# First version: raw-Bass software pipeline for the chunked test-time-training attention layer and the quantised SwiGLU block, with hand-placed semaphores and per-engine loops

A Trainium2 kernel in raw Bass, reviewed for correctness before it was run.

## The reference

~~~python
import numpy as np
import jax
import jax.numpy as jnp
def _softmax(x, axis=-1):
    return jax.nn.softmax(x, axis=axis)
def _gelu(x):
    return jax.nn.gelu(x, approximate=True)
def _silu(x):
    return jax.nn.silu(x)
def _sigmoid(x):
    return jax.nn.sigmoid(x)
def _layernorm(x, axis=-1, eps=1e-05):
    m = jnp.mean(x, axis=axis, keepdims=True)
    v = jnp.var(x, axis=axis, keepdims=True)
    return (x - m) / jnp.sqrt(v + eps)
def _scatter_add(tgt, idx, src, axis=0):
    return tgt.at[idx].add(src)
def _segment_sum(src, seg, n):
    return jax.ops.segment_sum(src, seg, n)
kernel_name = 'mk_sandwich_d1_jaxref_r8_a57384'
def setup_inputs(seed: int=0):
    np.random.seed(seed)
    _w = jnp.asarray
    def _L0_attn_setup():
        import jax, jax.numpy as jnp
        import numpy as np
        B, S, D = (8, 256, 128)
        key = jax.random.key(seed)
        k1, k2, k3, k4 = jax.random.split(key, 4)
        x = jax.random.normal(k1, (B, S, D), dtype=jnp.float32)
        W0 = jax.random.normal(k2, (D, D), dtype=jnp.float32) / jnp.sqrt(jnp.float32(D))
        Wkv = jax.random.normal(k3, (2 * D, D), dtype=jnp.float32) / jnp.sqrt(jnp.float32(D))
        bkv = jax.random.normal(k4, (2 * D,), dtype=jnp.float32) * 0.01
        eta = jnp.float32(0.1)
        return {'x': x, 'W0': W0, 'Wkv': Wkv, 'bkv': bkv, 'eta': eta}
    _L0_attn_in = _L0_attn_setup()
    def _L0_ffn_setup():
        import jax, jax.numpy as jnp
        import numpy as np
        DIM = 128
        HIDDEN = 384
        SCALE = 1.0 / 127.0
        def _dequant(w_int, dtype):
            return w_int.astype(dtype) * jnp.asarray(SCALE, dtype)
        key = jax.random.key(seed)
        k_x, k_g, k_u, k_d = jax.random.split(key, 4)
        x = jax.random.normal(k_x, (4, 256, DIM), dtype=jnp.float32)
        w_gate = jax.random.randint(k_g, (HIDDEN, DIM), -127, 128, dtype=jnp.int32)
        w_up = jax.random.randint(k_u, (HIDDEN, DIM), -127, 128, dtype=jnp.int32)
        w_down = jax.random.randint(k_d, (DIM, HIDDEN), -127, 128, dtype=jnp.int32)
        return {'x': x, 'w_gate': w_gate, 'w_up': w_up, 'w_down': w_down}
    _L0_ffn_in = _L0_ffn_setup()
    _d = {'L0_attn_x': _L0_attn_in['x'], 'L0_attn_W0': _L0_attn_in['W0'], 'L0_attn_Wkv': _L0_attn_in['Wkv'], 'L0_attn_bkv': _L0_attn_in['bkv'], 'L0_attn_eta': _L0_attn_in['eta'], 'L0_ffn_w_gate': _L0_ffn_in['w_gate'], 'L0_ffn_w_up': _L0_ffn_in['w_up'], 'L0_ffn_w_down': _L0_ffn_in['w_down']}
    _x0 = _d['L0_attn_x']
    _d['L0_attn_x'] = jax.random.normal(jax.random.fold_in(jax.random.key(seed), 1), (16, 256, 128), dtype=_x0.dtype)
    del _x0
    return _d
def reference(L0_attn_x, L0_attn_W0, L0_attn_Wkv, L0_attn_bkv, L0_attn_eta, L0_ffn_w_gate, L0_ffn_w_up, L0_ffn_w_down):
    def _L0_attn_ref(x, W0, Wkv, bkv, eta):
        import jax, jax.numpy as jnp
        import numpy as np
        B, S, D = (8, 256, 128)
        b, s, d = x.shape
        v = jnp.einsum('bsd,ed->bse', x, Wkv[d:, :]) + bkv[d:]
        scale = 2.0 / (b * d)
        def step(W, inp):
            xt, vt = inp
            y = xt @ W.T
            err = y - vt
            gW = scale * (err.T @ xt)
            return (W - eta * gW, y)
        xs = jnp.swapaxes(x, 0, 1)
        vs = jnp.swapaxes(v, 0, 1)
        _, ys = jax.lax.scan(step, W0, (xs, vs))
        return jnp.swapaxes(ys, 0, 1)
    def _L0_ffn_ref(x, w_gate, w_up, w_down):
        import jax, jax.numpy as jnp
        import numpy as np
        DIM = 128
        HIDDEN = 384
        SCALE = 1.0 / 127.0
        def _dequant(w_int, dtype):
            return w_int.astype(dtype) * jnp.asarray(SCALE, dtype)
        wg = _dequant(w_gate, x.dtype)
        wu = _dequant(w_up, x.dtype)
        wd = _dequant(w_down, x.dtype)
        gate = jnp.einsum('bsd,hd->bsh', x, wg)
        up = jnp.einsum('bsd,hd->bsh', x, wu)
        h = jax.nn.silu(gate) * up
        return jnp.einsum('bsh,dh->bsd', h, wd)
    x = L0_attn_x
    x = x + _layernorm(_L0_attn_ref(_layernorm(x, axis=-1), L0_attn_W0, L0_attn_Wkv, L0_attn_bkv, L0_attn_eta), axis=-1)
    x = x + _layernorm(_L0_ffn_ref(_layernorm(x, axis=-1), L0_ffn_w_gate, L0_ffn_w_up, L0_ffn_w_down), axis=-1)
    return x
_drawn_inputs = setup_inputs
def setup_inputs(seed=0):
    import zlib
    import numpy as np
    out = dict(_drawn_inputs(seed))
    spreads = {}
    factors = {'L0_attn_bkv': 64.0}
    for name, (base, spread) in spreads.items():
        noise = np.random.default_rng([zlib.crc32(name.encode()), seed]).standard_normal(out[name].shape)
        drawn = base * np.exp(spread * noise) if base else spread * noise
        out[name] = jnp.asarray(drawn.astype(out[name].dtype))
    for name, factor in factors.items():
        out[name] = (out[name] * factor).astype(out[name].dtype)
    return out
~~~

## The kernel

A first version; none has passed the check yet.

The kernel turns the 256-step scan into 32 chunks of 8 tokens by 16 batches. In each chunk it solves the triangular system for the errors through `(I+A)(I+A²)(I+A⁴)`, then updates the transposed weights `UT` once. Output centring is folded into the weights, so the later layer norms need only a mean square. The feed-forward part keeps integer gate and up weights in float32r and splits its activations into high and low parts. Five engine programs handle chunks in groups of two, all but `sync` with a static prologue, a rolled loop of three steps per trip and a static epilogue.

~~~python
from contextlib import ExitStack
import concourse.bass as bass
from concourse import mybir
F32 = mybir.dt.float32
F32R = mybir.dt.float32r
I32 = mybir.dt.int32
ALU = mybir.AluOpType
ACT = mybir.ActivationFunctionType
AX_X = mybir.AxisListType.X
def ttt_swiglu_kernel(nc, x, w0, wkv, bkv, eta, w_gate, w_up, w_down, out):
    BATCH, SEQ, D = x.shape
    HIDDEN = w_gate.shape[0]
    P = 128
    assert D == P and P % BATCH == 0 and HIDDEN % P == 0
    TS = P // BATCH
    CHUNKS = SEQ // TS
    GC = 2
    GROUPS = CHUNKS // GC
    HT = HIDDEN // P
    RING = 3
    assert TS == 8 and HT == 3 and CHUNKS % GC == 0
    EPS = 1e-5
    QSCALE = 1.0 / 127.0
    INV_SQRT_D = float(D) ** -0.5
    NSQ_COLS = P - 2 * BATCH
    MSQ_AT = 2 * BATCH
    HALF = P // 2
    LOADS = [(0, GC), (GC, 4 * GC), (4 * GC, CHUNKS)]
    with ExitStack() as ctx:
        def sb(name, shape, dt=F32):
            return ctx.enter_context(nc.sbuf_tensor(name, shape, dt))
        def psum(name, shape):
            return ctx.enter_context(nc.psum_tensor(name, shape, F32))
        def sem(name):
            return ctx.enter_context(nc.semaphore(name))
        X = sb("X", [P, CHUNKS, D])
        mean_var = sb("mean_var", [P, RING, GC, 2])
        neg_mean = sb("neg_mean", [P, CHUNKS])
        neg_mean_scaled = sb("neg_mean_scaled", [P, CHUNKS])
        rstd1 = sb("rstd1", [P, CHUNKS])
        shift1 = sb("shift1", [P, CHUNKS])
        raw_stats = sb("raw_stats", [P, RING, GC, 6])
        ident = sb("ident", [P, P])
        center = sb("center", [P, P])
        mask_m = sb("mask_m", [P, GC, P])
        mask_n = sb("mask_n", [P, GC, P])
        eps_col = sb("eps_col", [P, GC])
        neg_half = sb("neg_half", [P, GC])
        eta_col = sb("eta_col", [P, 1])
        neg_c = sb("neg_c", [P, 1])
        w0_rows = sb("w0_rows", [P, D])
        wv_rows = sb("wv_rows", [P, D])
        bias = sb("bias", [P, D])
        bias_mean = sb("bias_mean", [P, 1])
        bias_hi = sb("bias_hi", [P, D], F32R)
        bias_lo = sb("bias_lo", [P, D], F32R)
        bias_parts = sb("bias_parts", [P, D], F32R)
        half_ones = sb("half_ones", [P, P], F32R)
        half_ones_f = sb("half_ones_f", [P, P])
        UT = sb("UT", [P, D])
        WvT = sb("WvT", [P, D])
        gate_i = sb("gate_i", [P, HT, D], I32)
        up_i = sb("up_i", [P, HT, D], I32)
        down_i = sb("down_i", [P, HIDDEN], I32)
        gate_f = sb("gate_f", [P, HT, D])
        up_f = sb("up_f", [P, HT, D])
        down_f = sb("down_f", [P, HIDDEN])
        gateT = sb("gateT", [P, HT, P], F32R)
        upT = sb("upT", [P, HT, P], F32R)
        downT = sb("downT", [P, HT, D])
        xn = [sb(f"xn{k}", [P, GC, D]) for k in range(RING)]
        XT = [sb(f"XT{k}", [P, GC, P]) for k in range(RING)]
        TT = [sb(f"TT{k}", [P, GC, P]) for k in range(RING)]
        M = sb("M", [P, GC, P])
        N = sb("N", [P, GC, P])
        Nsq = sb("Nsq", [P, GC, P])
        Qs = sb("Qs", [P, GC, HALF])
        R = sb("R", [P, D])
        E = sb("E", [P, D])
        y = [sb(f"y{k}", [P, GC, D]) for k in range(RING)]
        xn3 = sb("xn3", [P, GC, D])
        x3hi = sb("x3hi", [P, GC * P], F32R)
        x3lo = sb("x3lo", [P, GC * P], F32R)
        silu = [sb(f"silu{t}", [P, GC * P]) for t in range(HT)]
        h = [sb(f"h{t}", [P, GC, P]) for t in range(HT)]
        squares = {i: sb(f"squares{i}", [P, GC, D]) for i in (2, 3, 4)}
        var1 = [sb(f"var1_{k}", [P, GC]) for k in range(RING)]
        meansq = {i: [sb(f"meansq{i}_{k}", [P, GC]) for k in range(RING)] for i in (2, 3, 4)}
        meansq_eps = {i: [sb(f"meansq_eps{i}_{k}", [P, GC]) for k in range(RING)] for i in (2, 3, 4)}
        rstd = {i: [sb(f"rstd{i}_{k}", [P, GC]) for k in range(RING)] for i in (2, 3, 4)}
        ps_tgn = psum("ps_tgn", [P, 4, P])
        ps_pq = psum("ps_pq", [P, 4, P])
        ps_chain = psum("ps_chain", [P, 4, P])
        ps_y = [psum(f"ps_y{j}", [P, 4, P]) for j in range(GC)]
        ps_gate = psum("ps_gate", [P, 4, P])
        ps_up = psum("ps_up", [P, 4, P])
        ps_down = psum("ps_down", [P, 4, P])
        x_loaded = [sem(f"x_loaded{i}") for i in range(len(LOADS))]
        attn_params_loaded = sem("attn_params_loaded")
        ffn_params_loaded = sem("ffn_params_loaded")
        stored = sem("stored")
        consts = sem("consts")
        scaled = sem("scaled")
        setup_psum = sem("setup_psum")
        u_updated = sem("u_updated")
        wv_ready = sem("wv_ready")
        ffn_psum = sem("ffn_psum")
        ffn_float = sem("ffn_float")
        ffn_ready = sem("ffn_ready")
        raw_done, mean_done = sem("raw_done"), sem("mean_done")
        neg_mean_done = sem("neg_mean_done")
        var1_done, rstd1_done, shift1_done = sem("var1_done"), sem("rstd1_done"), sem("shift1_done")
        xn_done = sem("xn_done")
        xt_psum, xt_done = sem("xt_psum"), sem("xt_done")
        gram_psum, m_done, n_done = sem("gram_psum"), sem("m_done"), sem("n_done")
        nsq_psum, nsq_done = sem("nsq_psum"), sem("nsq_done")
        im_done = sem("im_done")
        p_psum, p_added = sem("p_psum"), sem("p_added")
        q_psum, q_done = sem("q_psum"), sem("q_done")
        qq_psum, t_done = sem("qq_psum"), sem("t_done")
        r_psum, r_done = sem("r_psum"), sem("r_done")
        e_psum, e_done = sem("e_psum"), sem("e_done")
        du_psum = sem("du_psum")
        y_psum, y_done = sem("y_psum"), sem("y_done")
        sq_done = {i: sem(f"sq{i}_done") for i in (2, 3, 4)}
        sq_eps_done = {i: sem(f"sq{i}_eps_done") for i in (2, 3, 4)}
        rstd_done = {i: sem(f"rstd{i}_done") for i in (2, 3, 4)}
        x2_done, xn3_done = sem("x2_done"), sem("xn3_done")
        xn3_psum, x3hi_done, x3lo_done = sem("xn3_psum"), sem("x3hi_done"), sem("x3lo_done")
        gate_psum, up_psum = sem("gate_psum"), sem("up_psum")
        silu_done, h_done = sem("silu_done"), sem("h_done")
        down_psum = sem("down_psum")
        out_done = sem("out_done")
        def has(b, off):
            return not isinstance(b, int) or 0 <= b + off < GROUPS
        def at(b, value):
            return isinstance(b, int) and b == value
        def reached(eng, semaphore, value):
            if not isinstance(value, int) or value > 0:
                eng.wait_ge(semaphore, value)
        def run_steps(eng, step, ahead, behind):
            first_full, last_full = behind, GROUPS - 1 - ahead
            rounds = (last_full - first_full + 1) // RING
            for b in range(-ahead, first_full):
                step(b, b % RING)
            with eng.Fori(0, rounds) as i:
                for s in range(RING):
                    step(i * RING + (first_full + s), (first_full + s) % RING)
            for b in range(first_full + RING * rounds, GROUPS + behind):
                step(b, b % RING)
        x_rows = x.rearrange("b (n t) d -> t b n d", t=TS)
        out_rows = out.rearrange("b (n t) d -> t b n d", t=TS)
        block = ctx.enter_context(nc.Block())
        @block.sync
        def _(sp):
            def load_x(i):
                first, end = LOADS[i]
                for t in range(TS):
                    sp.dma_start(X[BATCH * t:BATCH * (t + 1), first:end, :],
                                 x_rows[t, :, first:end, :]).then_inc(x_loaded[i], 16)
            load_x(0)
            sp.dma_start(eta_col[:], eta.partition_broadcast(P)).then_inc(attn_params_loaded, 16)
            sp.dma_start(w0_rows[:], w0).then_inc(attn_params_loaded, 16)
            sp.dma_start(wv_rows[:], wkv[D:2 * D, :]).then_inc(attn_params_loaded, 16)
            sp.dma_start(bias[:], bkv[0, D:2 * D].partition_broadcast(P)).then_inc(attn_params_loaded, 16)
            load_x(1)
            sp.dma_start(gate_i[:], w_gate.rearrange("(t p) d -> p t d", p=P)).then_inc(ffn_params_loaded, 16)
            sp.dma_start(up_i[:], w_up.rearrange("(t p) d -> p t d", p=P)).then_inc(ffn_params_loaded, 16)
            sp.dma_start(down_i[:], w_down).then_inc(ffn_params_loaded, 16)
            load_x(2)
            with sp.Fori(0, GROUPS) as g:
                sp.wait_ge(out_done, g * GC + GC)
                for t in range(TS):
                    sp.dma_start(out_rows[t, :, bass.ds(g * GC, GC), :],
                                 X[BATCH * t:BATCH * (t + 1), bass.ds(g * GC, GC), :]).then_inc(stored, 16)
            sp.wait_ge(stored, 16 * TS * GROUPS)
        @block.gpsimd
        def _(pool):
            g = nc.gpsimd
            g.memset(ident[:], 0.0).then_inc(consts, 1)
            g.memset(mask_m[:], 1.0).then_inc(consts, 1)
            g.memset(mask_n[:], 1.0).then_inc(consts, 1)
            g.memset(eps_col[:], EPS).then_inc(consts, 1)
            g.memset(neg_half[:], -0.5).then_inc(consts, 1)
            g.memset(Nsq[:, :, NSQ_COLS:P], 0.0).then_inc(consts, 1)
            g.memset(half_ones_f[:], 2.0 / P).then_inc(consts, 1)
            pool.wait_ge(consts, 7)
            g.affine_select(out=ident[:], in_=ident[:], compare_op=ALU.not_equal, fill=1.0, base=0,
                            pattern=[[-1, P]], channel_multiplier=1).then_inc(consts, 1)
            v = mask_m[:].rearrange("p c (j i) -> p c j i", i=BATCH)
            g.affine_select(out=v, in_=v, compare_op=ALU.is_gt, fill=0.0, base=0,
                            pattern=[[0, GC], [BATCH, TS], [0, BATCH]], channel_multiplier=-1).then_inc(consts, 1)
            v = mask_n[:].rearrange("p c (j i) -> p c j i", i=BATCH)
            g.affine_select(out=v, in_=v, compare_op=ALU.is_ge, fill=0.0, base=-BATCH,
                            pattern=[[0, GC], [-BATCH, TS], [0, BATCH]], channel_multiplier=1).then_inc(consts, 1)
            def inverse_root(i, c, k):
                pool.wait_ge(sq_done[i], c * GC + GC)
                g.tensor_tensor(meansq_eps[i][k][:], meansq[i][k][:], eps_col[:], ALU.add).then_inc(sq_eps_done[i], 1)
                pool.wait_ge(sq_eps_done[i], c + 1)
                g.tensor_tensor(rstd[i][k][:], meansq_eps[i][k][:], neg_half[:], ALU.pow).then_inc(rstd_done[i], 1)
            def step(b, k):
                k1, k2 = (k - 1) % RING, (k - 2) % RING
                if has(b, -1):
                    inverse_root(2, b - 1, k1)
                if has(b, 3):
                    a = b + 3
                    cols = bass.ds(a * GC, GC)
                    pool.wait_ge(mean_done, a * GC + GC)
                    g.tensor_tensor(var1[k][:], mean_var[:, k, :, 1], eps_col[:], ALU.add).then_inc(var1_done, 1)
                    pool.wait_ge(var1_done, a + 1)
                    g.tensor_tensor(rstd1[:, cols], var1[k][:], neg_half[:], ALU.pow).then_inc(rstd1_done, 1)
                    pool.wait_ge(rstd1_done, a + 1)
                    pool.wait_ge(neg_mean_done, 2 * a + 2)
                    g.tensor_tensor(shift1[:, cols], neg_mean[:, cols], rstd1[:, cols], ALU.mult).then_inc(shift1_done, 1)
                if has(b, -1):
                    inverse_root(3, b - 1, k1)
                if has(b, 2):
                    a = b + 2
                    ident_both = ident[:].unsqueeze(1).to_broadcast([P, GC, P])
                    pool.wait_ge(m_done, a + 1)
                    g.tensor_tensor(TT[k1][:, :, :], M[:], ident_both, ALU.add).then_inc(im_done, 1)
                if has(b, -2):
                    inverse_root(4, b - 2, k2)
            run_steps(pool, step, 3, 2)
        @block.scalar
        def _(act):
            s = nc.scalar
            def square_sum(i, c, j, k, src, shift=0.0):
                s.activation(squares[i][:, j, :], src, ACT.Square, bias=shift, scale=INV_SQRT_D,
                             accum_out=meansq[i][k][:, j:j + 1]).then_inc(sq_done[i], 1)
            def silu_tile(c, t):
                act.wait_ge(gate_psum, c * HT + (t + 1))
                s.activation(silu[t][:], ps_gate[:, 0:GC, :].rearrange("p c r -> p (c r)"), ACT.Silu,
                             scale=QSCALE).then_inc(silu_done, 1)
            def evict_e(b, j):
                act.wait_ge(e_psum, b * GC + (j + 1))
                s.activation(E[:], ps_y[j][:, 0, :], ACT.Identity).then_inc(e_done, 1)
            def evict_y(b, j, k):
                act.wait_ge(y_psum, b * GC + (j + 1))
                s.activation(y[k][:, j, :], ps_y[j][:, 0, :], ACT.Identity).then_inc(y_done, 1)
            def square_y(b, j, k):
                act.wait_ge(y_done, b * GC + (j + 1))
                square_sum(2, b, j, k, y[k][:, j, :])
            def ffn_weights():
                act.wait_ge(ffn_psum, 1)
                s.activation(gateT[:], ps_gate[:, 0:HT, :], ACT.Identity).then_inc(ffn_ready, 1)
                act.wait_ge(ffn_psum, 2)
                s.activation(upT[:], ps_up[:, 0:HT, :], ACT.Identity).then_inc(ffn_ready, 1)
                act.wait_ge(ffn_psum, 3)
                s.activation(downT[:], ps_down[:, 0:HT, :], ACT.Identity).then_inc(ffn_ready, 1)
            def step(b, k):
                k1, k2 = (k - 1) % RING, (k - 2) % RING
                if has(b, 2):
                    a = b + 2
                    act.wait_ge(shift1_done, a + 1)
                    reached(act, du_psum, b * GC)
                    for j in range(GC):
                        n = a * GC + j
                        s.activation(xn[k1][:, j, :], X[:, n, :], ACT.Identity, bias=shift1[:, bass.ds(n, 1)],
                                     scale=rstd1[:, bass.ds(n, 1)]).then_inc(xn_done, 1)
                if has(b, -2):
                    silu_tile(b - 2, 0)
                if has(b, 0):
                    evict_e(b, 0)
                if has(b, -2):
                    silu_tile(b - 2, 1)
                if has(b, 2):
                    act.wait_ge(xt_psum, b + 3)
                    s.activation(XT[k1][:], ps_tgn[:, 0:GC, :], ACT.Identity).then_inc(xt_done, 1)
                if has(b, 0):
                    evict_y(b, 0, k)
                if has(b, -1):
                    for j in range(GC):
                        n = (b - 1) * GC + j
                        act.wait_ge(x2_done, n + 1)
                        square_sum(3, b - 1, j, k1, X[:, n, :], neg_mean_scaled[:, bass.ds(n, 1)])
                if has(b, -2):
                    silu_tile(b - 2, 2)
                if has(b, 1):
                    act.wait_ge(q_psum, b + 2)
                    s.activation(Qs[:], ps_pq[:, 0:GC, 0:HALF], ACT.Identity).then_inc(q_done, 1)
                if has(b, 0):
                    evict_e(b, 1)
                    square_y(b, 0, k)
                if has(b, -2):
                    act.wait_ge(down_psum, b - 1)
                    for j in range(GC):
                        square_sum(4, b - 2, j, k2, ps_down[:, j, :])
                if has(b, 0):
                    evict_y(b, 1, k)
                    square_y(b, 1, k)
                if has(b, 2):
                    act.wait_ge(nsq_psum, b + 3)
                    if at(b, -2):
                        act.wait_ge(consts, 7)
                    s.activation(Nsq[:, :, 0:NSQ_COLS], ps_tgn[:, 0:GC, 0:NSQ_COLS],
                                 ACT.Identity).then_inc(nsq_done, 1)
                if has(b, -1):
                    act.wait_ge(xn3_psum, b)
                    s.activation(x3hi[:], ps_pq[:, 0:GC, :].rearrange("p c r -> p (c r)"),
                                 ACT.Identity).then_inc(x3hi_done, 1)
                if at(b, -1):
                    ffn_weights()
            run_steps(act, step, 2, 2)
        @block.vector
        def _(dve):
            v = nc.vector
            def setup():
                dve.wait_ge(attn_params_loaded, 4 * 16)
                v.tensor_tensor(w0_rows[:], w0_rows[:], wv_rows[:], ALU.subtract).then_inc(scaled, 1)
                v.tensor_reduce(bias_mean[:], bias[:], AX_X, ALU.add).then_inc(scaled, 1)
                v.tensor_scalar(neg_c[:], eta_col[:], -2.0 / (BATCH * D), None, ALU.mult).then_inc(scaled, 1)
                dve.wait_ge(consts, 10)
                v.tensor_scalar(center[:], ident[:], 1.0 / D, None, ALU.subtract).then_inc(scaled, 1)
                dve.wait_ge(scaled, 3)
                v.tensor_scalar(mask_m[:], mask_m[:], neg_c[:, 0:1], None, ALU.mult).then_inc(scaled, 1)
                v.tensor_scalar(mask_n[:], mask_n[:], neg_c[:, 0:1], None, ALU.mult).then_inc(scaled, 1)
                v.tensor_scalar(bias_mean[:], bias_mean[:], 1.0 / D, None, ALU.mult).then_inc(scaled, 1)
                dve.wait_ge(scaled, 7)
                v.tensor_scalar(bias[:], bias[:], bias_mean[:, 0:1], None, ALU.subtract).then_inc(scaled, 1)
                v.tensor_copy(half_ones[:], half_ones_f[:]).then_inc(scaled, 1)
                dve.wait_ge(scaled, 8)
                v.tensor_copy(bias_hi[:], bias[:]).then_inc(scaled, 1)
                dve.wait_ge(scaled, 10)
                v.tensor_tensor(bias_lo[:], bias[:], bias_hi[:].bitcast(F32), ALU.subtract).then_inc(scaled, 1)
                v.tensor_copy(bias_parts[0:HALF, :], bias_hi[0:HALF, :].bitcast(F32)).then_inc(scaled, 1)
                dve.wait_ge(scaled, 11)
                v.tensor_copy(bias_parts[HALF:P, :], bias_lo[HALF:P, :].bitcast(F32)).then_inc(scaled, 1)
                dve.wait_ge(setup_psum, 1)
                v.tensor_copy(UT[:], ps_y[0][:, 0, :]).then_inc(u_updated, 1)
                dve.wait_ge(setup_psum, 2)
                v.tensor_copy(WvT[:], ps_y[1][:, 0, :]).then_inc(wv_ready, 1)
            def ffn_weights():
                dve.wait_ge(ffn_params_loaded, 3 * 16)
                v.tensor_copy(gate_f[:], gate_i[:]).then_inc(ffn_float, 1)
                v.tensor_copy(up_f[:], up_i[:]).then_inc(ffn_float, 1)
                v.tensor_copy(down_f[:], down_i[:]).then_inc(ffn_float, 1)
            def evict_r(b, j):
                dve.wait_ge(r_psum, b * GC + (j + 1))
                v.tensor_tensor(R[:], ps_chain[:, 0, :], bias[:], ALU.subtract).then_inc(r_done, 1)
            def update_u(b, j):
                dve.wait_ge(du_psum, b * GC + (j + 1))
                v.scalar_tensor_tensor(out=UT[:], in0=ps_chain[:, 1, :], scalar=neg_c[:, 0:1], in1=UT[:],
                                       op0=ALU.mult, op1=ALU.add).then_inc(u_updated, 1)
            def h_tile(c, t):
                dve.wait_ge(up_psum, c * HT + (t + 1))
                dve.wait_ge(silu_done, c * HT + (t + 1))
                v.scalar_tensor_tensor(out=h[t][:], in0=ps_up[:, 0:GC, :], scalar=QSCALE * QSCALE,
                                       in1=silu[t][:].rearrange("p (c r) -> p c r", c=GC),
                                       op0=ALU.mult, op1=ALU.mult).then_inc(h_done, 1)
            def step(b, k):
                k1, k2 = (k - 1) % RING, (k - 2) % RING
                if has(b, 3):
                    a = b + 3
                    for i, (first, _) in enumerate(LOADS):
                        if at(a * GC, first):
                            dve.wait_ge(x_loaded[i], 16 * TS)
                    for j in range(GC):
                        v.bn_stats(raw_stats[:, k, j, :], X[:, a * GC + j, :]).then_inc(raw_done, 1)
                    dve.wait_ge(raw_done, a * GC + GC)
                if has(b, 0):
                    evict_r(b, 0)
                if has(b, 3):
                    a = b + 3
                    for j in range(GC):
                        v.bn_aggr(mean_var[:, k, j, :], raw_stats[:, k, j, :]).then_inc(mean_done, 1)
                if has(b, 1):
                    a = b + 1
                    dve.wait_ge(im_done, a + 1)
                    dve.wait_ge(p_psum, a + 1)
                    t_cols = TT[(k + 1) % RING][:, :, MSQ_AT:P]
                    v.tensor_tensor(t_cols, ps_pq[:, 0:GC, MSQ_AT:P], t_cols, ALU.add).then_inc(p_added, 1)
                if has(b, 3):
                    a = b + 3
                    cols = bass.ds(a * GC, GC)
                    dve.wait_ge(mean_done, a * GC + GC)
                    v.tensor_scalar(neg_mean[:, cols], mean_var[:, k, :, 0], -1.0, None,
                                    ALU.mult).then_inc(neg_mean_done, 1)
                    v.tensor_scalar(neg_mean_scaled[:, cols], mean_var[:, k, :, 0], -INV_SQRT_D, None,
                                    ALU.mult).then_inc(neg_mean_done, 1)
                if at(b, -3):
                    setup()
                if has(b, -2):
                    h_tile(b - 2, 0)
                if has(b, -1):
                    c = b - 1
                    dve.wait_ge(rstd_done[2], b)
                    dve.wait_ge(y_done, b * GC)
                    for j in range(GC):
                        n = c * GC + j
                        v.scalar_tensor_tensor(out=X[:, n, :], in0=y[k1][:, j, :], scalar=rstd[2][k1][:, j:j + 1],
                                               in1=X[:, n, :], op0=ALU.mult, op1=ALU.add).then_inc(x2_done, 1)
                if has(b, 0):
                    update_u(b, 0)
                if has(b, -2):
                    h_tile(b - 2, 1)
                    h_tile(b - 2, 2)
                if has(b, 0):
                    evict_r(b, 1)
                if has(b, -1):
                    c = b - 1
                    dve.wait_ge(rstd_done[3], b)
                    dve.wait_ge(x2_done, b * GC)
                    for j in range(GC):
                        n = c * GC + j
                        v.tensor_scalar(xn3[:, j, :], X[:, n, :], neg_mean[:, bass.ds(n, 1)],
                                        rstd[3][k1][:, j:j + 1], ALU.add, ALU.mult).then_inc(xn3_done, 1)
                if has(b, 2):
                    dve.wait_ge(gram_psum, b + 3)
                    v.tensor_tensor(M[:], ps_tgn[:, 0:GC, :], mask_m[:], ALU.mult).then_inc(m_done, 1)
                    v.tensor_tensor(N[:], ps_tgn[:, 0:GC, :], mask_n[:], ALU.mult).then_inc(n_done, 1)
                if has(b, 1):
                    a = b + 1
                    dve.wait_ge(qq_psum, a + 1)
                    dve.wait_ge(p_added, a + 1)
                    quarter = TT[(k + 1) % RING][0:HALF, :, HALF:P]
                    v.tensor_tensor(quarter, ps_pq[0:HALF, 0:GC, HALF:P], quarter, ALU.add).then_inc(t_done, 1)
                if has(b, 0):
                    update_u(b, 1)
                if at(b, -2):
                    ffn_weights()
                if has(b, -1):
                    dve.wait_ge(xn3_psum, b)
                    dve.wait_ge(x3hi_done, b)
                    v.tensor_tensor(x3lo[:], ps_pq[:, 0:GC, :].rearrange("p c r -> p (c r)"),
                                    x3hi[:].bitcast(F32), ALU.subtract).then_inc(x3lo_done, 1)
                if has(b, -2):
                    c = b - 2
                    dve.wait_ge(rstd_done[4], c + 1)
                    for j in range(GC):
                        n = c * GC + j
                        v.scalar_tensor_tensor(out=X[:, n, :], in0=ps_down[:, j, :], scalar=rstd[4][k2][:, j:j + 1],
                                               in1=X[:, n, :], op0=ALU.mult, op1=ALU.add).then_inc(out_done, 1)
            run_steps(dve, step, 3, 2)
        @block.tensor
        def _(pe):
            mm = nc.tensor.matmul
            def setup():
                pe.wait_ge(scaled, 4)
                mm(ps_y[0][:, 0, :], w0_rows[:], center[:], start=True, stop=True).then_inc(setup_psum, 1)
                mm(ps_y[1][:, 0, :], wv_rows[:], center[:], start=True, stop=True).then_inc(setup_psum, 1)
            def ffn_weights():
                for i, (src, dst) in enumerate(((gate_f, ps_gate), (up_f, ps_up))):
                    pe.wait_ge(ffn_float, i + 1)
                    for t in range(HT):
                        last = nc.tensor.transpose(dst[:, t, :], src[:, t, :], ident[:])
                    last.then_inc(ffn_psum, 1)
                pe.wait_ge(ffn_float, 3)
                for t in range(HT):
                    last = mm(ps_down[:, t, :], down_f[:, t * P:(t + 1) * P], center[:], start=True, stop=True)
                last.then_inc(ffn_psum, 1)
            def chain_r(b, j, k):
                n = b * GC + j
                pe.wait_ge(u_updated, n + 1)
                pe.wait_ge(xt_done, b + 1)
                mm(ps_chain[:, 0, :], XT[k][:, j, :], UT[:], start=True, stop=True).then_inc(r_psum, 1)
            def chain_e(b, j, k):
                n = b * GC + j
                pe.wait_ge(r_done, n + 1)
                pe.wait_ge(t_done, b + 1)
                if at(n, 0):
                    pe.wait_ge(wv_ready, 1)
                reached(pe, y_done, n - 1)
                mm(ps_y[j][:, 0, :], TT[k][:, j, :], R[:], start=True, stop=False,
                   skip_group_check=True).then_inc(e_psum, 1)
            def chain_u(b, j, k):
                n = b * GC + j
                pe.wait_ge(e_done, n + 1)
                mm(ps_chain[:, 1, :], xn[k][:, j, :], E[:], start=True, stop=True).then_inc(du_psum, 1)
                mm(ps_y[j][:, 0, :], XT[k][:, j, :], WvT[:], start=False, stop=False, skip_group_check=True)
                if at(n, 0):
                    pe.wait_ge(scaled, 13)
                mm(ps_y[j][:, 0, :], half_ones[:], bias_parts[:], start=False, stop=True,
                   skip_group_check=True).then_inc(y_psum, 1)
            def gate_up(c, t):
                if t == 0:
                    pe.wait_ge(x3hi_done, c + 1)
                    pe.wait_ge(x3lo_done, c + 1)
                    if at(c, 0):
                        pe.wait_ge(ffn_ready, 3)
                reached(pe, silu_done, c * HT + t)
                flat = ps_gate[:, 0:GC, :].rearrange("p c r -> p (c r)")
                mm(flat, gateT[:, t, :], x3hi[:], start=True, stop=False)
                mm(flat, gateT[:, t, :], x3lo[:], start=False, stop=True).then_inc(gate_psum, 1)
                reached(pe, h_done, c * HT + t)
                flat = ps_up[:, 0:GC, :].rearrange("p c r -> p (c r)")
                mm(flat, upT[:, t, :], x3hi[:], start=True, stop=False)
                mm(flat, upT[:, t, :], x3lo[:], start=False, stop=True).then_inc(up_psum, 1)
            def down(c, j):
                if j == 0:
                    reached(pe, out_done, c * GC)
                for t in range(HT):
                    pe.wait_ge(h_done, c * HT + (t + 1))
                    last = mm(ps_down[:, j, :], h[t][:, j, :], downT[:, t, :], start=(t == 0), stop=(t == HT - 1))
                if j == GC - 1:
                    last.then_inc(down_psum, 1)
            def step(b, k):
                k1, kn = (k - 1) % RING, (k + 1) % RING
                if has(b, 0):
                    chain_r(b, 0, k)
                if has(b, -2):
                    gate_up(b - 2, 0)
                if has(b, 1):
                    pe.wait_ge(nsq_done, b + 2)
                    pe.wait_ge(im_done, b + 2)
                    reached(pe, t_done, b + 1)
                    reached(pe, x3lo_done, b - 1)
                    for j in range(GC):
                        last = mm(ps_pq[:, j, MSQ_AT:P], Nsq[:, j, :], TT[kn][:, j, MSQ_AT:P], start=True, stop=True)
                    last.then_inc(p_psum, 1)
                if has(b, 0):
                    chain_e(b, 0, k)
                if has(b, -2):
                    gate_up(b - 2, 1)
                if has(b, 2):
                    a = b + 2
                    pe.wait_ge(xn_done, a * GC + GC)
                    reached(pe, nsq_done, b + 2)
                    if at(b, -2):
                        pe.wait_ge(consts, 10)
                    for j in range(GC):
                        last = nc.tensor.transpose(ps_tgn[:, j, :], xn[k1][:, j, :], ident[:])
                    last.then_inc(xt_psum, 1)
                if has(b, 0):
                    chain_u(b, 0, k)
                if has(b, -2):
                    gate_up(b - 2, 2)
                if has(b, 1):
                    pe.wait_ge(p_added, b + 2)
                    for j in range(GC):
                        last = mm(ps_pq[:, j, 0:HALF], Nsq[:, j, :], TT[kn][:, j, HALF:P], start=True, stop=True)
                    last.then_inc(q_psum, 1)
                if has(b, 0):
                    chain_r(b, 1, k)
                if has(b, -2):
                    down(b - 2, 0)
                if has(b, 2):
                    pe.wait_ge(xt_done, b + 3)
                    for j in range(GC):
                        last = mm(ps_tgn[:, j, :], XT[k1][:, j, :], XT[k1][:, j, :], start=True, stop=True)
                    last.then_inc(gram_psum, 1)
                if has(b, 0):
                    chain_e(b, 1, k)
                if has(b, -2):
                    down(b - 2, 1)
                if has(b, 1):
                    pe.wait_ge(q_done, b + 2)
                    for j in range(GC):
                        last = mm(ps_pq[0:HALF, j, HALF:P], Nsq[:, j, 0:HALF], Qs[:, j, :], start=True, stop=True)
                    last.then_inc(qq_psum, 1)
                if has(b, 0):
                    chain_u(b, 1, k)
                if has(b, 2):
                    pe.wait_ge(m_done, b + 3)
                    pe.wait_ge(n_done, b + 3)
                    for j in range(GC):
                        last = mm(ps_tgn[:, j, 0:NSQ_COLS], M[:, j, :], N[:, j, 0:NSQ_COLS], start=True, stop=True)
                    last.then_inc(nsq_psum, 1)
                if has(b, -1):
                    pe.wait_ge(xn3_done, b * GC)
                    if has(b, 1):
                        pe.wait_ge(t_done, b + 2)
                    for j in range(GC):
                        last = nc.tensor.transpose(ps_pq[:, j, :], xn3[:, j, :], ident[:])
                    last.then_inc(xn3_psum, 1)
                if at(b, -2):
                    ffn_weights()
            setup()
            run_steps(pe, step, 2, 2)
_NAMES = ["L0_attn_x", "L0_attn_W0", "L0_attn_Wkv", "L0_attn_bkv", "L0_attn_eta",
          "L0_ffn_w_gate", "L0_ffn_w_up", "L0_ffn_w_down"]
def kernel(**inputs):
    import numpy as np
    import concourse.bacc as bacc
    from concourse.bass_utils import run_bass_kernel_spmd
    nc = bacc.Bacc("TRN2", target_bir_lowering=False, num_devices=1)
    arrays, args = {}, []
    for name in _NAMES:
        a = np.ascontiguousarray(inputs[name])
        if a.ndim < 2:
            a = a.reshape(1, -1)
        arrays[name + "_dram"] = a
        args.append(nc.dram_tensor(name + "_dram", a.shape, mybir.dt.from_np(a.dtype), kind="ExternalInput").ap())
    shape = inputs["L0_attn_x"].shape
    out = nc.dram_tensor("out_dram", shape, F32, kind="ExternalOutput").ap()
    ttt_swiglu_kernel(nc, *args, out)
    result = run_bass_kernel_spmd(nc, [arrays], core_ids=[0])
    return result.results[0]["out_dram"]
~~~

## The check

The check is the build for the chip, then a run in the instruction-level simulator with its race detector on. The run must end, and the outputs must be finite and agree with the reference within bounds. The ways it can end:

A. it passes
B. a data race: two accesses to the same memory (SBUF, PSUM or DRAM) that nothing orders, a PSUM bank conflict among them
C. a semaphore race: a wait that different increments can meet, or an increment or clear that is not ordered with a wait and can change what the wait sees
D. deadlock or hang: instructions wait on each other for ever, whether the build finds the cycle, the simulator stops, or the run times out
E. NaN or inf turns up in an output or on the way
F. wrong values: finite, but they differ from the reference by more than the check allows
G. a read of memory that was never written or still holds another tile's data, or an access out of bounds
H. the build refuses the kernel: no space, an operand or instruction that the hardware rules do not allow, or a check of the builder such as low-precision accumulation
I. the chip stops the program with an error

## The review, before the run

**Step schedule.** PE and ACT run `run_steps(…, 2, 2)`: static b = -2..1, four trips covering 2..13, static 14..17. Pool and DVE run ahead 3: static -3..1, three trips covering 2..10, static 11..17. Ring slots agree everywhere: `k1` serves groups b+2 and b-1, and `(k+1) % RING` serves b+1.

**Least trusted place.** `at(c, 0)` in `gate_up` guards `pe.wait_ge(ffn_ready, 3)`. Group c = 0 runs at b = 2, the first rolled step, where `c` is symbolic. `at` returns False, so this wait is never emitted. What remains is `pe.wait_ge(x3hi_done, c + 1)`. ACT produces that in step 1, after its `ffn_weights()` at the end of step -1. ScalarE is a strict FIFO (Trainium skill, "PSUM — Partial Sum Buffer"), so `gateT`, `upT` and the reads of `ps_gate` and `ps_up` are finished by then. `downT` and `ps_down` follow through `silu_done` and `h_done`. This is safe unless the detector ignores one engine's completion order.

The other `at` guards fire in static steps: `x_loaded` at b = -3, -2, 1; `wv_ready` and `scaled` 13 at b = 0; `consts` at b = -2.

**PSUM.** Eight one-bank tensors fill PSUM exactly.
- `ps_tgn`: transpose, XT, Gram, M/N, square, Nsq. Each hand-off waits, and the next transpose waits `nsq_done` b+2.
- `ps_pq`: p, `p_added`, q, `q_done`, qq, `t_done`, xn3 transpose, x3hi, x3lo. The next p waits `x3lo_done` b-1. At b = 15 and 16, where p is absent, `gate_up`'s `x3lo_done` wait covers it.
- `ps_chain`: R and dU share a bank, but `u_updated`, `r_done` and `e_done` serialise them.
- `ps_y[j]`: the mid-group read of E finishes (`e_done`) before the two accumulating matmuls. The next E waits `y_done` n-1, which is exactly the previous use of that bank. No other `start=True` reaches it in between.

**SBUF reuse.**
- `xn` waits `du_psum` 2b.
- `XT` reuse follows ACT's earlier `y_psum` wait.
- `TT` reuse follows `m_done`, hence the Gram matmul and earlier E matmuls.
- `M` waits on Pool through `im_done` b+2.
- `Nsq` reuse relies on qq preceding the squaring matmul on PE, whose matmuls complete in program order (Trainium skill, "TensorE: Matmul & The Clock Gate").
- `mean_var` reuse is covered because `evict_r(b, 0)` precedes `bn_aggr`.
- `silu`, `h`, `x3hi`, `x3lo`, `R` and `E` each close through a returning semaphore.

**Counts.** `consts` reaches 7 then 10; `scaled` reaches 13; `attn_params_loaded` 64; `ffn_params_loaded` 48; each `x_loaded` 128; `stored` 2048. Compute semaphores each have one producing engine. DMA semaphores are waited only at their totals.

**Deadlock.** Walking step b with step b-1 complete, every PE wait is met by an earlier instruction on the other engines. For example, `m_done` needs `rstd_done[3]`, which needs `sq_done[3]`, then `x2_done`, then `rstd_done[2]` from the previous step's squares. No cycle appears; the prologue also closes.

**Same-engine reads.** `raw_done`, `mean_done`, `y_done`, `x2_done`, `p_added`, `var1_done` and `sq_eps_done` are all waited by their own engine.

**Initialisation.** `Nsq` columns 96..127 are memset and the rest evicted. q fills columns 0..63 before `Qs` is read. qq fills the quadrant that DVE adds.

**Mathematics.** `mask_m` keeps 16j > p, giving Aᵀ; `mask_n` keeps p ≥ 16(j+1), giving A. A² needs only columns below 96, and A⁴ only the 64×64 corner. `half_ones` sums 64 rows of 1/64, so hi + lo restores the bias. Centred y leaves the mean of x unchanged, so reusing `neg_mean` is right. `QSCALE` enters three times, as required.

**Build doubts.** `eta` arrives as [1, 1] and goes through `partition_broadcast` into a [P, 1] tile, whereas `bkv` drops its leading dimension first. Pointer scalars such as `shift1[:, bass.ds(n, 1)]` have run-time addresses. Pool uses `ALU.pow` with a tensor exponent. None is shown to be illegal, but none is confirmed by the code.

Chances: A 0.58, B 0.10, C 0.03, D 0.03, E 0.01, F 0.05, G 0.02, H 0.17, I 0.01.

Forecast: A.

## The result

The version passed the check.

## Why

The run shows one pass and no variant. What follows is read from the code, and every slip named below is not run.

**The wait that is never emitted.** `at(c, 0)` in `gate_up` is true only for a Python integer. Group 0 enters at step 2. For the tensor engine step 2 is the first rolled step, so `pe.wait_ge(ffn_ready, 3)` is absent from the program. The order comes from `pe.wait_ge(x3hi_done, c + 1)`. ACT raises that count to 1 in step 1, and its three evictions stand at the end of step -1, earlier in the same in-order engine. So `gateT` and `upT` are written, and `ps_gate` and `ps_up` are read, before the first gate matmul. `downT` and `ps_down` follow through `silu_done` and `h_done`. If ACT's `ffn_weights()` stood at the end of step 1, after `x3hi`, that count would rise first and the gate matmuls could read unwritten weights.

**The same helper on the input loads.** `LOADS` starts at chunks 0, 2 and 8. These are groups 0, 1 and 4, which DVE takes at steps -3, -2 and 1. Step 1 is the last static step of the prologue. A third load starting at `5 * GC` would be met at step 2, where `a * GC` is symbolic. Its `x_loaded` wait would vanish and `bn_stats` would race the DMA.

**The shared bank `ps_pq`.** PE, ACT and DVE pass it along in each step: `p_psum`, `p_added`, `q_psum`, `q_done`, `qq_psum`, `t_done`, `xn3_psum`, `x3hi_done`, `x3lo_done`. The transpose of `xn3` waits `pe.wait_ge(t_done, b + 2)`. Its other wait, `xn3_done`, and the earlier `m_done` and `n_done` all come before `t_done` in DVE order. Without the `t_done` wait, the transpose could overwrite the 64×64 quarter that DVE still adds, in the same bank. The next use of the bank is safe because `gate_up(b - 2, 0)` waits `x3lo_done` b-1 early in each full step.

**The triangular factor.** Pool writes `I + M` into `TT` and raises `im_done`; the first product waits `pe.wait_ge(im_done, b + 2)`. No other PE wait before that product covers Pool's write for that group. Without the line, PE could read `TT` before it is written or while it still holds an older group's factor.

**Ring slots.** `xn`, `XT`, `TT` and `y` have three buffers each.
- For `xn`, group b+2 takes the slot of group b-1, and `reached(act, du_psum, b * GC)` asks for exactly 2(b-1)+2 weight-update products on PE.
- For `y`, ACT rewrites the slot of group b-3 after it waited that group's `x2_done` in step b-2.

**Accumulation in `ps_y[j]`.** E is read in mid-group. `chain_u` waits `e_done` before it adds the value product and the bias. Each j has its own bank, so no other `start=True` clears the written-bits between the parts.

**Numbers.** A chunk has eight token blocks and A is strictly lower in blocks, so A⁸ = 0 and three factors give the exact inverse. The dropped columns of A² and everything in A⁴ outside its 64×64 corner are structural zeros. The bias is split into high and low parts, and 64 rows of 1/64 for each part restore it. The gate and up weights are integers of at most 127 in magnitude, and the activations are split the same way.

**Not settled.** The pass does not say which waits are needed. Several look redundant: `xn`'s `du_psum` wait is already implied by ACT's earlier `y_psum` wait. The margin to the error bound is not printed.

## On a chip

No run on a chip is shown. The Trainium skill, "PSUM — Partial Sum Buffer", says that two engines meeting in one bank and quadrant make the run return an error status, though it reaches its end, and can corrupt data; by the code the hand-offs forbid this, but a simulator pass does not show it on silicon. The accuracy there of Pool's `ALU.pow`, of the `Silu` table and of float32r products is also not run.

## The review in hindsight

The forecast was right. The deciding step was to work out that "Group c = 0 runs at b = 2, the first rolled step, where `c` is symbolic", and then not to stop at the missing wait. The review looked for what else orders the same data and found `x3hi_done`, raised by ACT after its evictions. It also placed each remaining `at` guard on a wait in a static step by number.

Two gaps are real. It gave no order for the reuse of `y[k]` or the `meansq` rings; ACT's own wait on `x2_done` in step b-2 closes the first. It kept 0.17 on a refused build because of `eta`'s `partition_broadcast`, run-time scalar addresses and Pool's `ALU.pow` with a tensor exponent. The code alone could not settle these; the run did, since the build accepted all three.

## What to carry to other kernels

When a helper emits a wait only for a Python integer, compute at which step each guarded case occurs and whether that step is unrolled or rolled. A wait that vanishes is not yet a fault: look for another semaphore that the same in-order engine raises after the guarded work. In a PSUM bank passed among several engines, list the full hand-off chain and check that the first write of the next use is ordered after every reader of the last one.
